# A change to a kernel

A Trainium2 kernel in raw Bass. Each change is traced through the code before it is run; then its result is given, and at the end why.

## The inputs

The reference program's inputs, by name, type and shape:

~~~text
x: float32 [64, 256, 256]
ctx_768: float32 [64, 77, 192]
L0_xattn_Wq: float32 [256, 512]
L0_xattn_Wk: float32 [192, 512]
L0_xattn_Wv: float32 [192, 512]
L0_xattn_Wo: float32 [512, 256]
L0_xattn_bo: float32 [256]
L0_ffn_sim_matrix: float32 [256, 16]
L0_ffn_gates: float32 [16]
L0_ffn_q_proj: float32 [16, 256, 64]
L0_ffn_k_proj: float32 [16, 256, 64]
L0_ffn_v_proj: float32 [16, 256, 64]
L0_ffn_o_proj: float32 [16, 64, 256]
~~~

## The kernel

This version passes the check below. Parts that the changes do not touch are left out, as marked.

~~~python
import concourse.bass as bass
from concourse import mybir
from concourse.alu_op_type import AluOpType as ALU
from contextlib import ExitStack
F32 = mybir.dt.float32
F32R = mybir.dt.float32r
U32 = mybir.dt.uint32
ACT = mybir.ActivationFunctionType
AX = mybir.AxisListType
def xattn_moe_kernel(nc, x, ctx_in, Wq, Wk, Wv, Wo, bo, sim_matrix, gates, q_proj, k_proj, v_proj, o_proj, out, rw_dram):
    B, T, C = x.shape
    NC, DC = ctx_in.shape[1:]
    P = 128
    NT = T // P
    CC = C // P
    INNER = Wq.shape[1]
    D = 64
    H = INNER // D
    HC = INNER // P
    GB = 3
    GROUPS = (B + GB - 1) // GB
    KEYS = GB * NC
    KP = KEYS + KEYS % 2
    TK = KP // 2
    HN = H * NC
    PC = (HN + P - 1) // P
    REST = HN - (PC - 1) * P
# ... lines 28 to 36 left out
    A_ORDER = ("E0", "S0", "S1", "S2", "S3", "E1", "E2", "PT0", "PT1", "PT2", "E3", "M1", "XT", "M2", "M3", "Y", "L1", "L2")
    A_BANKS = 3
    JOBS = ({"E0": ("k", 3), "E1": ("g", 5), "E2": ("v", 0), "E3": ("g", 6), "M1": ("g", 7), "M2": ("v", 1), "L1": ("u", 0),
             "L2": ("u", 1)},
            {"E0": ("v", 2), "E1": ("u", 2), "E2": ("u", 3), "E3": ("u", 4), "M1": ("u", 5), "M2": ("v", 3), "M3": ("ct", 0),
             "L1": ("u", 6), "L2": ("u", 7)},
            {"E0": ("k", 0), "E1": ("k", 1), "E2": ("g", 0), "E3": ("g", 1), "M1": ("g", 2), "M2": ("k", 2), "L1": ("g", 3),
             "L2": ("g", 4)})
# ... lines 45 to 52 stand in the diff
    C_QK, C_S, C_PT, C_PV = 0, 1, 2, 3
    assert B_FILLS % B_BANKS == 0
# ... lines 55 to 64 left out
    def at(per_batch, n, which):
        return per_batch * n + which + 1
    def on(n):
        return 0 <= n < B
    def job(i, slot):
        if slot not in JOBS[i % 3] or i < -1:
            return None
# ... lines 72 to 79 stand in the diff
                if b * NC < k1 and (b + 1) * NC > k0]
    def first_rows(f):
        pieces = []
        for b, j0, j1, row in u_rows(f):
# ... lines 84 to 88 left out
    FIRST_Dblock = 6
    first_stores = [1] * H + [len(first_rows(f)) + sum(b > 0 for b, *rest in u_rows(f)) for f in range(H)]
    def first_stored(before):
        return [16 * sum(first_stores[s] for s in range(before) if s % FIRST_Dblock == k) for k in range(FIRST_Dblock)]
    es = ExitStack()
    with es:
# ... lines 95 to 98 left out
        def sem(name):
            return es.enter_context(nc.semaphore(name))
# ... lines 101 to 119 left out
        x2_tiles = [x2_first, *[late_tiles[:, k * NT * C:(k + 1) * NT * C].rearrange("p (t c) -> p t c", t=NT) for k in range(2)]]
# ... lines 121 to 128 left out
        ct = sb("ct", [TK, 2, 2 * P])
        xT = split("xT", [P, CC, T])
# ... lines 131 to 133 left out
        draft = sb("draft", [P, 2, 4 * C], F32R)
# ... lines 135 to 139 left out
        pT = [w_[:, :].rearrange("p (a b) -> p a b", a=PC) for w_ in (pT_hi, pT_lo)]
# ... lines 141 to 170 left out
        p2T = [mixs[1][:, 2 * k:2 * k + 2, :].rearrange("p a b -> p (a b)")[:, 0:3 * P].rearrange("p (a b) -> p a b", a=3)
# ... lines 172 to 177 stand in the diff
        def bank_a(slot):
            return banks_a[A_ORDER.index(slot) % A_BANKS]
        def first_bank(kind, f):
            return banks_a[OPENING.index((kind, f)) % A_BANKS]
        def bank_job(gm, kind, f):
            if kind == "ct":
# ... lines 184 to 196 stand in the diff
            return banks_c[{C_QK: 1, C_S: 0, C_PT: 1, C_PV: 0}[fill]]
        bank_rT, bank_y2 = banks_c[0], banks_c[1]
        xt_fill, xt_hi, xt_evac = sem("xt_fill"), sem("xt_hi"), sem("xt_evac")
        s_fill = sem("s_fill")
        pt_fill, pt_hi, pt_evac = sem("pt_fill"), sem("pt_hi"), sem("pt_evac")
        y_fill, y_evac = sem("y_fill"), sem("y_evac")
        ct_fill, ct_hi, ct_evac = sem("ct_fill"), sem("ct_hi"), sem("ct_evac")
        kv_fill, kv_hi, kv_evac = sem("kv_fill"), sem("kv_hi"), sem("kv_evac")
# ... lines 205 to 211 stand in the diff
        rT_fill, y2_fill, y2_evac = sem("rT_fill"), sem("y2_fill"), sem("y2_evac")
        c_fill, c_hi, c_evac = sem("c_fill"), sem("c_hi"), sem("c_evac")
        x_in, ct_in, y_out = sem("x_in"), sem("ct_in"), sem("y_out")
        ln_stats = [sem(f"ln_stats{k}") for k in (1, 2)]
        ln_var = [sem(f"ln_var{k}") for k in (1, 2)]
        ln_pow = [sem(f"ln_pow{k}") for k in (1, 2)]
        ln_done = [sem(f"ln_done{k}") for k in (1, 2)]
        rn_step = sem("rn_step")
        xb_ready = sem("xb_ready")
        s_max_ready, p_exp, p_sum_ready, p_ready = sem("s_max_ready"), sem("p_exp"), sem("p_sum_ready"), sem("p_ready")
        top_ready, idx_ready = sem("top_ready"), sem("idx_ready")
        pool_step = sem("pool_step")
        g_ready, e_ready, w_ready, w_sum_ready = sem("g_ready"), sem("e_ready"), sem("w_ready"), sem("w_sum_ready")
        rw_ready, qkv_ready, v2_ready = sem("rw_ready"), sem("qkv_ready"), sem("v2_ready")
# ... lines 226 to 228 left out
        consts, wt_in, wt_hi, wt_ready = sem("consts"), [sem(f"wt_in{k}") for k in range(3)], sem("wt_hi"), sem("wt_ready")
# ... lines 230 to 284 left out
                            wo2_rows[:, k * EP // 2:(k + 1) * EP // 2, :], EP // 2) for k in range(2)],
# ... lines 286 to 292 stand in the diff
        block = es.enter_context(nc.Block())
        @block.sync
        def _(sp):
            def load_x(n):
                if n:
                    sp.wait_ge(xb_ready, at(1, n - 1, 0))
                    sp.wait_ge(ln_done[0], at(NT, n - 1, NT - 1))
                sp.dma_start(xt[:, :, :], x[n, :, :].rearrange("(t p) c -> p t c", p=P)).then_inc(x_in, 16)
            def load_ctx(gm):
                if gm:
                    sp.wait_ge(ct_fill, at(1, gm - 1, 0))
                rows = ctx_in[GB * gm:min(GB * gm + GB, B), :, :].rearrange("b k d -> (b k) d")
                for k in range(2):
                    keys = slice(k * TK, min((k + 1) * TK, rows.shape[0]))
                    count = keys.stop - keys.start
                    if count > 0:
                        sp.dma_start(ct[0:count, k, 0:DC], rows[keys, :]).then_inc(ct_in, 16)
# ... lines 310 to 322 stand in the diff
                        sp.dma_start(uo[p0:p0 + count, chunk, :, :].rearrange("p l c -> p (l c)").bitcast(F32),
                                     src[row:row + count, e * 2 * C:(e + 1) * 2 * C].bitcast(F32)).then_inc(out_sem, 16)
                for b, k0, k1, row in u_rows(f):
                    if gm or b:
                        sp.dma_start(u_dram[gm, b, :, :].rearrange("(h k) x -> k h x", h=H)[k0:k1, 2 * hc:2 * hc + 2, :],
                                     src[row:row + k1 - k0, :].bitcast(F32).rearrange("p (h x) -> p h x", h=2)
                                     ).then_inc(out_sem, 16)
# ... lines 330 to 337 stand in the diff
                sp.wait_ge(s_fill, at(2 * NT, n - 1, 3))
                sp.dma_start(gq[:, :, :, :, :].rearrange("p a b c d -> p (a b c d)").bitcast(F32), g_dram[gm, b, :, :]).then_inc(g_in, 16)
# ... lines 340 to 347 stand in the diff
                sp.wait_ge(y_fill, at(1, n - 1, 0))
                full = (PC - 1) * P
                sp.dma_start(uo[:, 0:PC - 1, :, :].rearrange("p a b c -> p a (b c)").bitcast(F32),
# ... lines 351 to 353 left out
            def store(n):
                sp.wait_ge(y2_evac, at(1, n, 0))
                sp.dma_start(out[n, :, :].rearrange("(t p) c -> p t c", p=P), y[:, :, :]).then_inc(y_out, 16)
            load_ctx(0)
            def load_weights(pieces):
                for k in pieces:
                    if k >= SLOTS:
                        sp.wait_ge(wt_ready, max(p for p in range(k) if STAGE[p] == STAGE[k]) + 1)
                    for view, src in PIECES[k][0]:
                        sp.dma_start(view(stage[STAGE[k]]), src).then_inc(wt_in[STAGE[k]], 16)
# ... lines 364 to 370 left out
            sp.dma_start(bo_all[:, :], bo.partition_broadcast(P)).then_inc(small_in, 16)
            def step(i):
                def turn(slot):
                    if job(i, slot):
                        gm, kind, f = job(i, slot)
                        if kind == "g":
                            store_g(gm, f)
                        elif kind == "u":
                            store_u(gm, f)
                def weights(at_step, *pieces):
                    if i == at_step:
                        load_weights(pieces)
                if i % 3 == 2 and i // 3 + 3 < GROUPS:
# ... lines 384 to 419 stand in the diff
        @block.tensor
        def _(pe):
            def product(dst, lhs, rhs, start=True, stop=True):
                nc.tensor.matmul(dst, lhs[1], rhs[0], start=start, stop=False)
                nc.tensor.matmul(dst, lhs[0], rhs[1], start=False, stop=False)
                return nc.tensor.matmul(dst, lhs[0], rhs[0], start=False, stop=stop)
            def part(pair, *at_):
                return [t[at_] for t in pair]
            def freed(slot, i):
                for back in range(A_BANKS, 3 * len(A_ORDER), A_BANKS):
                    place = A_ORDER.index(slot) - back
                    held, at_step = A_ORDER[place % len(A_ORDER)], i + place // len(A_ORDER)
                    if held[:2] == "PT":
# ... lines 433 to 458 stand in the diff
                if kind == "ct":
# ... lines 460 to 476 left out
            def weights(n, piece):
                if n == 0:
                    pe.wait_ge(wt_ready, piece + 1)
            def a_xT(n):
                pe.wait_ge(ln_done[0], at(NT, n, NT - 1))
                for cc in range(CC):
                    for t in range(NT):
                        last = nc.tensor.transpose(bank_xt(n)[:, cc * T + t * P:cc * T + (t + 1) * P],
                                                   xn[:, t, cc * P:(cc + 1) * P], ident[:, :])
                last.then_inc(xt_fill, 1)
# ... lines 487 to 492 left out
                        last = nc.tensor.transpose(bank_job(gm, "ct", 0)[:, k * KP + tile * TK:k * KP + tile * TK + count],
                                                   ct[0:count, tile, k * P:(k + 1) * P], ident[0:count, 0:count])
# ... lines 495 to 510 left out
            def j_g(gm, f):
                hc, cc = f // 2, f % 2
# ... lines 513 to 520 left out
            def j_u(gm, f):
                hc, tile = f // 2, f % 2
# ... lines 523 to 530 left out
            def a_s(n, j):
                half, t = j // 2, j % 2
                if j == 0:
                    pe.wait_ge(xt_evac, at(1, n, 0))
                    if n:
                        pe.wait_ge(g_in, 16 * n)
                    else:
                        pe.wait_ge(g_evac, at(H, 0, H - 1))
                for cc in range(CC):
                    last = product(bank_s(n, j)[:, 0:HB * NC].rearrange("p (a b) -> p a b", a=2),
                                   part(xT, slice(None), cc, slice(t * P, (t + 1) * P)),
                                   [gq[:, 2 * half:2 * half + 2, cc, k, :] for k in range(2)], cc == 0, cc == CC - 1)
                last.then_inc(s_fill, 1)
            def a_pT(n, k):
                if k == 0:
                    pe.wait_ge(p_ready, at(2, n, 1))
                for t, chunk in ([(0, c) for c in range(PC - 1)], [(t, PC - 1) for t in range(NT)], [(1, c) for c in range(PC - 1)])[k]:
                    rows, col = (REST, t) if chunk == PC - 1 else (P, chunk)
                    last = nc.tensor.transpose(bank_pt(n, k)[0:rows, col * P:(col + 1) * P],
                                               probs[:, t, chunk * P:chunk * P + rows], ident[:, :])
                last.then_inc(pt_fill, 1)
            def a_y(n, t):
                if t == 0:
# ... lines 554 to 567 stand in the diff
                    last.then_inc(y_fill, 1)
# ... lines 569 to 653 left out
            for k, (kind, f) in enumerate(OPENING):
# ... lines 655 to 667 left out
                    j_g(0, f)
# ... lines 669 to 684 stand in the diff
                def fill(slot, n, fn, *k):
                    if on(n):
                        freed(slot, i)
                        fn(n, *k)
                def turn(slot):
# ... lines 690 to 703 left out
                turn("E0")
# ... lines 705 to 735 stand in the diff
                do(now, b_qkv, 1)
                turn("M3")
                do(now, b_qkv, 2)
# ... lines 739 to 751 left out
        def _(act):
            copy = ACT.Copy
            def split_weights(k):
                hi = PIECES[k][1]
                act.wait_ge(wt_in[STAGE[k]], 16 * loads_before(k))
                nc.scalar.activation(hi, stage[STAGE[k]][:, 0:hi.shape[1]], copy).then_inc(wt_hi, 1)
# ... lines 758 to 762 left out
            def a_xT(n):
                act.wait_ge(xt_fill, at(1, n, 0))
                nc.scalar.activation(xT[0][:, :, :].rearrange("p a b -> p (a b)"), bank_xt(n)[:, :], copy).then_inc(xt_hi, 1)
# ... lines 766 to 779 left out
            def j_k(gm, hc):
                act.wait_ge(kv_fill, at(H, gm, hc))
                if hc >= 2:
                    act.wait_ge(g_fill, at(H, gm, 2 * hc - 3))
                elif gm == 0:
                    act.wait_ge(pad_done, 4)
                else:
                    act.wait_ge(u_fill, at(H, gm - 1, 2 * hc + 5))
                stacks(bank_job(gm, "k", hc), hc % 2, keys)
            def j_v(gm, hc):
                act.wait_ge(kv_fill, at(H, gm, HC + hc))
                if hc < 2:
                    act.wait_ge(g_fill, at(H, gm, 2 * hc + 5))
# ... lines 793 to 810 stand in the diff
                if f >= FIRST_Dblock:
                    act.wait_ge(first_out[slot], first_stored(f)[slot])
                src = bank_job(0, "g", f)[:, 0:2 * KP].rearrange("p (h x) -> p h x", h=2)
                nc.scalar.activation(gq[:, f // 2, f % 2, 0, :].rearrange("p (h k) -> p h k", h=2), src[:, :, 0:NC], copy)
# ... lines 815 to 825 stand in the diff
                    dst = first_dblock[slot][0:TK, :]
                dst = dst.rearrange("p (h l c) -> p l h c", h=2, l=2)
                nc.scalar.activation(dst[:, 0], bank_job(gm, "u", f)[0:TK, :].rearrange("p (h c) -> p h c", h=2), copy).then_inc(u_hi, 1)
            def a_exp(n, j):
                half, t = j // 2, j % 2
                act.wait_ge(s_max_ready, at(2 * NT, n, j))
                for k in range(HB):
                    h = half * HB + k
                    last = nc.scalar.activation(probs[:, t, h * NC:(h + 1) * NC], bank_s(n, j)[:, k * NC:(k + 1) * NC], ACT.Exp,
                                                bias=s_max[:, j, k:k + 1], accum_out=p_sum[:, half, 0, t, k:k + 1])
                last.then_inc(p_exp, 1)
            def a_pT(n, k):
# ... lines 838 to 867 left out
            def ln1_b(n):
                if n:
                    act.wait_ge(xt_fill, at(1, n - 1, 0))
                    act.wait_ge(pt_fill, at(3, n - 1, 2))
                ln_b(0, n, xt, xn)
# ... lines 873 to 878 stand in the diff
            def c_part(n, fill, dst, src):
# ... lines 880 to 893 left out
                                         accum_out=p2_sum[:, 0, t:t + 1]).then_inc(p2_exp, 1)
# ... lines 895 to 900 stand in the diff
                if n:
# ... lines 902 to 905 left out
            def c_rw(n):
# ... lines 907 to 919 left out
            for kind, f in OPENING:
# ... lines 921 to 930 left out
                    j_g(0, f)
# ... lines 932 to 949 stand in the diff
                def turn(slot):
                    if job(i, slot):
                        gm, kind, f = job(i, slot)
# ... lines 953 to 960 left out
                        else:
# ... lines 962 to 1000 stand in the diff
                do(now, b_first, 0)
                do(before, c_pT)
                do(now, b_first, 1)
                turn("L1")
                do(before, c_pv)
                do(before, c_mix, 0)
# ... lines 1007 to 1019 stand in the diff
        def _(dve):
# ... lines 1021 to 1029 left out
            def split_weights(k):
                dve.wait_ge(wt_hi, k + 1 if k < CC else k + 1 - CC)
                for lo, hi, rows, cols in PIECES[k][2]:
                    last = V.tensor_tensor(lo, stage[STAGE[k]][rows, cols], hi.bitcast(F32), ALU.subtract)
                last.then_inc(wt_ready, 1)
# ... lines 1035 to 1058 left out
            def ln1_a(n):
                dve.wait_ge(x_in, 16 * (n + 1))
                ln_a(0, n, xt)
# ... lines 1062 to 1076 left out
            def a_xT(n):
                hi, lo = flat(xT, slice(None), slice(None), slice(None))
                dve.wait_ge(xt_hi, at(1, n, 0))
                V.tensor_tensor(lo, bank_xt(n)[:, :], hi.bitcast(F32), ALU.subtract).then_inc(xt_evac, 1)
# ... lines 1081 to 1095 left out
            def j_v(gm, hc):
                dve.wait_ge(kv_hi, at(H, gm, HC + hc))
                stacks(bank_job(gm, "v", hc), hc % 2, keys)
            def first_g(f):
# ... lines 1100 to 1103 left out
                V.tensor_tensor(dst[:, 1, :, 1:GB], src[:, :, NC:KEYS].rearrange("p h (b k) -> p h b k", b=GB - 1),
                                dst[:, 0, :, 1:GB].bitcast(F32), ALU.subtract).then_inc(g_evac, 1)
            def j_g(gm, f):
                dve.wait_ge(g_hi, at(H, gm, f))
                if gm == 0:
# ... lines 1109 to 1121 stand in the diff
                dve.wait_ge(s_fill, at(2 * NT, n, j))
                V.tensor_reduce(s_max[:, j, :], bank_s(n, j)[:, 0:HB * NC].rearrange("p (a b) -> p a b", a=HB), AX.X, ALU.max,
                                negate=True).then_inc(s_max_ready, 1)
            def a_psum(n, half):
                dve.wait_ge(p_exp, at(2 * NT, n, 2 * half + 1))
                if n:
                    dve.wait_ge(p_ready, at(2, n - 1, half))
                V.reciprocal(p_sum[:, half, 1, :, :], p_sum[:, half, 0, :, :]).then_inc(p_sum_ready, 1)
            def a_pT(n, k):
# ... lines 1131 to 1134 left out
                else:
                    cols = slice(k // 2 * P, (k // 2 + 1) * P)
                    V.tensor_tensor(pT[1][:, 0:PC - 1, cols], bank_pt(n, k)[:, :].rearrange("p (a b) -> p a b", a=PC - 1),
                                    pT[0][:, 0:PC - 1, cols].bitcast(F32), ALU.subtract).then_inc(pt_evac, 1)
# ... lines 1139 to 1145 stand in the diff
                V.tensor_tensor(x2T[1][:, :, t * P:(t + 1) * P], bank_b(B_XT + t)[:, 0:CC * P].rearrange("p (a b) -> p a b", a=CC),
                                x2T[0].bitcast(F32)[:, :, t * P:(t + 1) * P], ALU.subtract).then_inc(b_evac, 1)
# ... lines 1148 to 1213 left out
            def c_y(n):
                dve.wait_ge(y2_fill, at(1, n, 0))
# ... lines 1216 to 1222 stand in the diff
                def turn(slot):
                    if job(i, slot):
                        gm, kind, f = job(i, slot)
# ... lines 1226 to 1233 left out
                        else:
# ... lines 1235 to 1291 stand in the diff
                do(before, c_pT)
                do(now, b_qkv, 2)
                do(now, b_qkv, 3)
                do(before, c_mix, 0)
                do(before, c_mix, 1)
                turn("L1")
                do(now, b_qkv, 4)
# ... lines 1299 to 1311 stand in the diff
            def sim_sums():
# ... lines 1313 to 1330 left out
            for kind, f in OPENING:
# ... lines 1332 to 1349 left out
                    j_g(0, f)
# ... lines 1351 to 1365 stand in the diff
                step(i)
        @block.gpsimd
        def _(pool):
# ... lines 1369 to 1384 left out
            def power(n, k):
                pool.wait_ge(ln_var[k], at(k + 2, n, k + 1))
                m = (k + 1) * NT
                src = pow_in[k][:, :, :].rearrange("p a b -> p (a b)")[:, 0:m]
                dst = pow_out[k][:, :, :].rearrange("p a b -> p (a b)")[:, 0:m]
                if n:
                    pool.wait_ge(ln_done[k], at(NT, n - 1, NT - 1))
                    if k == 1:
                        pool.wait_ge(rn_step, at(3, n - 1, 0))
                G.tensor_tensor(dst, src, expo[:, 0:m], ALU.pow).then_inc(ln_pow[k], 1)
                pool.wait_ge(ln_pow[k], at(1, n, 0))
                G.tensor_tensor(shift[k][:, :], minus[k][:, :], pow_out[k][:, 0, :], ALU.mult).then_inc(ln_shift[k], 1)
# ... lines 1397 to 1444 left out
            def c_v(n):
                pool.wait_ge(qkv_ready, at(NT, n, NT - 1))
                if n:
                    pool.wait_ge(y2_fill, at(1, n - 1, 0))
# ... lines 1449 to 1453 left out
            def a_p(n, half):
                pool.wait_ge(p_sum_ready, at(2, n, half))
                part = probs[:, :, half * HB * NC:(half + 1) * HB * NC].rearrange("p t (h k) -> p t h k", h=HB)
# ... lines 1457 to 1476 stand in the diff
                do(now, b_route_1)
                do(now, b_route_2)
                do(now, b_w)
                do(now, b_rw)
                do(nxt, a_xb)
            power(0, 0)
            a_xb(0)
            pool.wait_ge(sim_norm, 2)
# ... lines 1485 to 1490 stand in the diff
        'L0_ffn_gates', 'L0_ffn_q_proj', 'L0_ffn_k_proj', 'L0_ffn_v_proj', 'L0_ffn_o_proj']
# ... lines 1492 to 1509 left out
~~~

## The check

Each version is built for the chip and then run in the instruction-level simulator with its race detector on. The run must end, and the outputs must be finite and agree with the reference within bounds. A version can fail by a data race, a semaphore race, a deadlock, NaN or inf, wrong values, a read of memory that it has not written, or a refusal by the build. The simulator fills memory that was never written with NaN and refuses most reads of bytes that still belong to an earlier tile.

## Change 1, to the kernel above

~~~diff
--- before.py
+++ after.py
@@ -45,8 +45,8 @@
     SLOT = {job: slot for jobs in JOBS for slot, job in jobs.items()}
     OPENING = (("ct", 0), ("k", 0), ("k", 1), ("g", 0), ("g", 1), ("xT", 0), ("k", 2), ("g", 2), ("g", 3), ("k", 3), ("g", 4),
                ("g", 5), ("v", 0), ("g", 6), ("g", 7), ("s", 0), ("s", 1), ("v", 1), ("s", 2), ("s", 3), ("u", 0), ("u", 1),
-               ("v", 2), ("u", 2), ("u", 3), ("pT", 0), ("pT", 1), ("v", 3), ("pT", 2), ("u", 4), ("u", 5), ("u", 6), ("u", 7),
-               ("ct", 1), ("y", 0))
+               ("v", 2), ("u", 2), ("u", 3), ("pT", 0), ("pT", 1), ("v", 3), ("pT", 2), ("u", 4), ("u", 5), ("xT", 1), ("u", 6),
+               ("u", 7), ("ct", 1), ("s", 4), ("s", 5), ("s", 6), ("s", 7))
     assert len(A_ORDER) % A_BANKS == 0
     B_XT, B_QKV = 0, 2
     B_FILLS, B_BANKS = B_QKV + NT * EP, 3
@@ -72,8 +72,23 @@
         kind, f = JOBS[i % 3][slot]
         gm = i // 3 + (2 if kind == "ct" or i % 3 == 2 else 1)
         return (gm, kind, f) if 1 <= gm < GROUPS else None
-    def stored(gm):
-        return 16 * (H // 2 + H) * (gm - 1)
+    DRAFT = {"E1": 0, "E2": 2, "E3": 3, "M1": 1, "L1": 0, "L2": 1}
+    FIRST_USE = (0, 1, 4, 5)
+    def step_of(gm, kind, f):
+        r = [SLOT[kind, f] in jobs and jobs[SLOT[kind, f]] == (kind, f) for jobs in JOBS].index(True)
+        return 3 * (gm - 1) + r if r < 2 else 3 * (gm - 2) + 2
+    def stored(draft_k, i, slot, itself):
+        count = 0
+        for at_step in range(-1, i + 1):
+            for s in A_ORDER:
+                if at_step == i and s == slot and not itself:
+                    return count
+                if DRAFT.get(s) == draft_k and job(at_step, s):
+                    gm, kind, f = job(at_step, s)
+                    count += {"g": 16, "u": 16 * len(u_rows(f))}.get(kind, 0)
+                if at_step == i and s == slot:
+                    return count
+        return count
     def u_rows(f):
         k0, k1 = (0, TK) if f % 2 == 0 else (TK, KEYS)
         return [(b, max(k0 - b * NC, 0), min(k1 - b * NC, NC), max(b * NC - k0, 0)) for b in range(GB)
@@ -172,6 +187,7 @@
                for k in range(2)]
         first_dblock = [draft[:, 0, :], draft[:, 1, :], *[mixs[k][:, j * EP // 2:(j + 1) * EP // 2, :].rearrange("p a b -> p (a b)")
                                                           for k in range(2) for j in range(2)]]
+        dblock = [first_dblock[k] for k in FIRST_USE]
         banks_a = [es.enter_context(nc.psum_tensor(f"bank_a{k}", [P, 512], F32)) for k in range(A_BANKS)]
         banks_b = [es.enter_context(nc.psum_tensor(f"bank_b{k}", [P, 512], F32)) for k in range(B_BANKS)]
         banks_c = [es.enter_context(nc.psum_tensor(f"bank_c{k}", [P, 512], F32)) for k in range(2)]
@@ -184,13 +200,11 @@
                 return first_bank(kind, gm) if gm < 2 else bank_a(SLOT[kind, f])
             return bank_a(SLOT[kind, f]) if gm else first_bank(kind, f)
         def bank_xt(n):
-            return bank_a("XT") if n else first_bank("xT", 0)
+            return bank_a("XT") if n > 1 else first_bank("xT", n)
         def bank_s(n, j):
-            return bank_a(f"S{j}") if n else first_bank("s", j)
+            return bank_a(f"S{j}") if n > 1 else first_bank("s", 2 * NT * n + j)
         def bank_pt(n, k):
             return bank_a(f"PT{k}") if n else first_bank("pT", k)
-        def bank_y(n):
-            return bank_a("Y") if n else first_bank("y", 0)
         def bank_b(fill):
             return banks_b[fill % B_BANKS]
         def bank_c(fill):
@@ -205,7 +219,7 @@
         g_fill, g_hi, g_evac = sem("g_fill"), sem("g_hi"), sem("g_evac")
         u_fill, u_hi, u_evac = sem("u_fill"), sem("u_hi"), sem("u_evac")
         g_in, u_in = sem("g_in"), sem("u_in")
-        draft_out = [sem(f"draft_out{k}") for k in range(2)]
+        draft_out = [sem(f"draft_out{k}") for k in range(4)]
         first_out = [sem(f"first_out{k}") for k in range(FIRST_Dblock)]
         wq_fill, wq_hi = sem("wq_fill"), sem("wq_hi")
         b_fill, b_hi, b_evac = sem("b_fill"), sem("b_hi"), sem("b_evac")
@@ -286,7 +300,7 @@
         ]
         W_K, W_Q, W_V, W_O, W_QKV, W_O2 = 0, 2, 3, 5, (7, 9, 11, 13), 15
         assert len(PIECES) == W_O2 + 1 and all(piece[1] is None or piece[1].shape[1] <= SP_COLS for piece in PIECES)
-        STAGE = (0, 1, 2, 0, 1, 2, 0, 1, 2, 0, 1, 2, 1, 2, 1, 1)
+        STAGE = (0, 1, 2, 0, 1, 2, 0, 1, 2, 0, 1, 2, 1, 1, 1, 1)
         def loads_before(piece):
             return sum(len(PIECES[k][0]) for k in range(piece + 1) if STAGE[k] == STAGE[piece])
         SPLIT_AFTER = {("k", 1): (W_V,), ("k", 2): (W_O - 1, W_O)}
@@ -310,13 +324,14 @@
                         sp.dma_start(ct[0:count, k, DC:2 * P], rows[keys, P:DC]).then_inc(ct_in, 16)
             def store_g(gm, f):
                 sp.wait_ge(g_evac, at(H, gm, f))
-                b0, src, out_sem = (0, draft[:, f % 2, :], draft_out[f % 2]) if gm else (1, first_dblock[f % FIRST_Dblock], first_out[f % FIRST_Dblock])
+                at_k = DRAFT[SLOT["g", f]]
+                b0, src, out_sem = (0, dblock[at_k], draft_out[at_k]) if gm else (1, first_dblock[f % FIRST_Dblock], first_out[f % FIRST_Dblock])
                 sp.dma_start(g_dram[gm, b0:GB, :, f * 4 * NC:(f + 1) * 4 * NC].rearrange("b p x -> p b x"),
                              src[:, b0 * 4 * NC:GB * 4 * NC].bitcast(F32).rearrange("p (b x) -> p b x", x=4 * NC)
                              ).then_inc(out_sem, 16)
             def store_u(gm, f):
-                hc, slot = f // 2, (H + f) % FIRST_Dblock
-                src, out_sem = (draft[:, f % 2, :], draft_out[f % 2]) if gm else (first_dblock[slot], first_out[slot])
+                hc, slot, at_k = f // 2, (H + f) % FIRST_Dblock, DRAFT[SLOT["u", f]]
+                src, out_sem = (dblock[at_k], draft_out[at_k]) if gm else (first_dblock[slot], first_out[slot])
                 sp.wait_ge(u_evac, at(H, gm, f))
                 if gm == 0:
                     for e, row, chunk, p0, count in first_rows(f):
@@ -330,8 +345,9 @@
             def load_g(n):
                 gm, b = n // GB, n % GB
                 if gm:
-                    for k in range(2):
-                        sp.wait_ge(draft_out[k], stored(gm) + 16 * (H // 2))
+                    for k in range(4):
+                        if stored(k, step_of(gm, "g", H - 1), SLOT["g", H - 1], True):
+                            sp.wait_ge(draft_out[k], stored(k, step_of(gm, "g", H - 1), SLOT["g", H - 1], True))
                 else:
                     for k in range(FIRST_Dblock):
                         sp.wait_ge(first_out[k], first_stored(H)[k])
@@ -340,8 +356,8 @@
             def load_u(n):
                 gm, b = n // GB, n % GB
                 if gm:
-                    for k in range(2):
-                        sp.wait_ge(draft_out[k], stored(gm + 1))
+                    for k in range(4):
+                        sp.wait_ge(draft_out[k], stored(k, step_of(gm, "u", H - 1), SLOT["u", H - 1], True))
                 else:
                     for k in range(FIRST_Dblock):
                         sp.wait_ge(first_out[k], first_stored(2 * H)[k])
@@ -384,36 +400,34 @@
                     load_ctx(i // 3 + 3)
                 if i % 3 == 2 and on(i + 1) and i + 1 > 0:
                     load_u(i + 1)
-                turn("E0")
-                weights(1, 15)
-                if on(i + 2) and i + 2 > 0:
+                if on(i + 2) and i + 2 > 1:
                     load_g(i + 2)
-                weights(-1, 9)
-                weights(0, 12)
+                weights(0, 11)
                 turn("E1")
-                weights(0, 13)
+                weights(1, 14)
                 if on(i - 2):
                     store(i - 2)
                 turn("E2")
+                weights(0, 12)
                 turn("E3")
-                weights(-1, 10)
+                weights(1, 15)
                 turn("M1")
-                weights(-1, 11)
-                weights(0, 14)
-                turn("M2")
+                weights(-1, 9)
                 if i % 3 != 1 and on(i + 2):
                     load_u(i + 2)
                 if on(i + 3):
                     load_x(i + 3)
+                weights(-1, 10)
+                weights(0, 13)
                 turn("L1")
                 turn("L2")
             for f in range(H):
                 store_g(0, f)
             load_x(1)
+            load_g(1)
             for f in range(H):
                 store_u(0, f)
-                if f == 3:
-                    load_weights(range(6, 9))
+            load_weights(range(6, 9))
             for i in range(-1, B + 2):
                 step(i)
             sp.wait_ge(y_out, 16 * B)
@@ -433,26 +447,24 @@
                         if on(at_step + 1) and at_step >= 0:
                             return pe.wait_ge(pt_evac, at(3, at_step + 1, int(held[2])))
                     elif held == "Y":
-                        if on(at_step + 1) and at_step >= 0:
+                        if on(at_step + 1):
                             return pe.wait_ge(y_evac, at(1, at_step + 1, 0))
                     elif held == "XT":
-                        if on(at_step + 2) and at_step >= -1:
+                        if on(at_step + 2) and at_step >= 0:
                             return pe.wait_ge(xt_evac, at(1, at_step + 2, 0))
                     elif held[0] == "S":
-                        if on(at_step + 1) and at_step >= 0:
+                        if on(at_step + 1) and at_step >= 1:
                             return pe.wait_ge(p_exp, at(2 * NT, at_step + 1, int(held[1])))
                     elif job(at_step, held):
                         return taken(*job(at_step, held))
                 return first_taken(*[held for held in OPENING if first_bank(*held) is bank_a(slot)][-1])
             def first_taken(kind, f):
                 if kind == "xT":
-                    pe.wait_ge(xt_evac, at(1, 0, 0))
+                    pe.wait_ge(xt_evac, at(1, f, 0))
                 elif kind == "s":
-                    pe.wait_ge(p_exp, at(2 * NT, 0, f))
+                    pe.wait_ge(p_exp, at(2 * NT, f // (2 * NT), f % (2 * NT)))
                 elif kind == "pT":
                     pe.wait_ge(pt_evac, at(3, 0, f))
-                elif kind == "y":
-                    pe.wait_ge(y_evac, at(1, 0, 0))
                 else:
                     taken(f if kind == "ct" else 0, kind, f)
             def taken(gm, kind, f):
@@ -554,14 +566,14 @@
                     if n:
                         pe.wait_ge(u_in, 32 * n)
                     else:
-                        for k in range(FIRST_Dblock):
-                            pe.wait_ge(first_out[k], first_stored(2 * H)[k])
+                        for s in range(H, 2 * H, 2):
+                            pe.wait_ge(first_out[s % FIRST_Dblock], first_stored(s + 1)[s % FIRST_Dblock])
                     pe.wait_ge(pt_evac, at(3, n, 1))
                 else:
                     pe.wait_ge(pt_evac, at(3, n, 2))
                 for chunk in range(PC):
                     rows = slice(0, REST if chunk == PC - 1 else P)
-                    last = product(bank_y(n)[:, t * C:(t + 1) * C],
+                    last = product(bank_a("Y")[:, t * C:(t + 1) * C],
                                    [w_[rows, chunk, t * P:(t + 1) * P] for w_ in pT],
                                    [uo[rows, chunk, k, :] for k in range(2)], chunk == 0, chunk == PC - 1)
                 if t == NT - 1:
@@ -669,16 +681,14 @@
                 elif kind == "u":
                     j_u(0, f)
                 elif kind == "xT":
-                    a_xT(0)
+                    a_xT(f)
                 elif kind == "s":
-                    a_s(0, f)
-                elif kind == "pT":
+                    a_s(f // (2 * NT), f % (2 * NT))
+                else:
                     a_pT(0, f)
-                else:
-                    a_y(0, 0)
-                    a_y(0, 1)
             def step(i):
-                nxt, ahead, now, before, earlier = i + 2, i + 1 or -1, i, i - 1, i - 2
+                nxt, ahead, now, before, earlier = i + 2, i + 1, i, i - 1, i - 2
+                normed, rows, probs_of = [n if n >= start else -1 for n, start in ((nxt, 2), (ahead, 2), (ahead, 1))]
                 def do(n, fn, *k):
                     if on(n):
                         fn(n, *k)
@@ -705,31 +715,31 @@
                 do(before, c_rT)
                 do(before, b_qkv, 7)
                 do(earlier, c_y, 0)
-                fill("S0", ahead, a_s, 0)
+                fill("S0", rows, a_s, 0)
                 do(before, b_qkv, 8)
-                fill("S1", ahead, a_s, 1)
+                fill("S1", rows, a_s, 1)
                 do(earlier, c_y, 1)
                 do(before, b_qkv, 9)
-                fill("S2", ahead, a_s, 2)
+                fill("S2", rows, a_s, 2)
                 do(before, b_qkv, 10)
-                fill("S3", ahead, a_s, 3)
+                fill("S3", rows, a_s, 3)
                 do(earlier, c_y, 2)
                 do(before, b_qkv, 11)
                 turn("E1")
                 do(earlier, c_y, 3)
                 turn("E2")
                 do(before, b_qkv, 12)
-                fill("PT0", ahead, a_pT, 0)
-                fill("PT1", ahead, a_pT, 1)
+                fill("PT0", probs_of, a_pT, 0)
+                fill("PT1", probs_of, a_pT, 1)
                 do(before, b_qkv, 13)
-                fill("PT2", ahead, a_pT, 2)
+                fill("PT2", probs_of, a_pT, 2)
                 do(before, b_qkv, 14)
                 turn("E3")
                 do(before, b_qkv, 15)
                 do(now, b_xT, 0)
                 do(now, b_xT, 1)
                 turn("M1")
-                fill("XT", nxt, a_xT)
+                fill("XT", normed, a_xT)
                 turn("M2")
                 do(before, c_qk)
                 do(now, b_qkv, 0)
@@ -793,18 +803,24 @@
                 else:
                     act.wait_ge(u_fill, at(H, gm, 2 * hc - 3))
                 stacks(bank_job(gm, "v", hc), hc % 2, keys)
+            def draft_free(gm, kind, f):
+                i, slot = step_of(gm, kind, f), SLOT[kind, f]
+                at_k = DRAFT[slot]
+                if stored(at_k, i, slot, False):
+                    act.wait_ge(draft_out[at_k], stored(at_k, i, slot, False))
+                else:
+                    act.wait_ge(first_out[FIRST_USE[at_k]], first_stored(2 * H)[FIRST_USE[at_k]])
+                if at_k >= 2 and on(i - 2):
+                    act.wait_ge(y2_fill, at(1, i - 2, 0))
+                return dblock[at_k]
             def j_g(gm, f):
-                slot = f % 2
                 act.wait_ge(g_fill, at(H, gm, f))
                 if gm == 0:
                     first_g(f)
                     return
-                if gm == 1 and f < 2:
-                    act.wait_ge(first_out[slot], first_stored(2 * H)[slot])
-                if gm > 1 or f >= 2:
-                    act.wait_ge(draft_out[slot], stored(gm) + 16 * (f // 2))
+                to = draft_free(gm, "g", f)
                 src = bank_job(gm, "g", f)[:, 0:2 * KP].rearrange("p (h x) -> p h x", h=2)[:, :, 0:KEYS]
-                dst = draft[:, slot, 0:GB * 4 * NC].rearrange("p (b l h k) -> p l h b k", b=GB, l=2, h=2)
+                dst = to[:, 0:GB * 4 * NC].rearrange("p (b l h k) -> p l h b k", b=GB, l=2, h=2)
                 nc.scalar.activation(dst[:, 0], src.rearrange("p h (b k) -> p h b k", b=GB), copy).then_inc(g_hi, 1)
             def first_g(f):
                 slot = f % FIRST_Dblock
@@ -815,11 +831,9 @@
                 dst = first_dblock[slot][:, 0:GB * 4 * NC].rearrange("p (b l h k) -> p l h b k", b=GB, l=2, h=2)
                 nc.scalar.activation(dst[:, 0, :, 1:GB], src[:, :, NC:KEYS].rearrange("p h (b k) -> p h b k", b=GB - 1), copy).then_inc(g_hi, 1)
             def j_u(gm, f):
-                slot = f % 2
                 act.wait_ge(u_fill, at(H, gm, f))
                 if gm:
-                    act.wait_ge(draft_out[slot], stored(gm) + 16 * (H // 2) + 32 * (f // 2))
-                    dst = draft[0:TK, slot, :]
+                    dst = draft_free(gm, "u", f)[0:TK, :]
                 else:
                     slot = (H + f) % FIRST_Dblock
                     act.wait_ge(first_out[slot], first_stored(H + f)[slot])
@@ -873,6 +887,8 @@
             def ln2_b(n):
                 if n:
                     act.wait_ge(b_fill, b_at(n - 1, B_XT + 1))
+                else:
+                    act.wait_ge(wt_ready, 9 + 1)
                 if n > 1:
                     act.wait_ge(mix_lo, at(4, n - 2, 1))
                 ln_b(1, n, x2_tiles[n % 3], x2n)
@@ -895,6 +911,7 @@
             def c_pT(n):
                 if n:
                     act.wait_ge(y2_fill, at(1, n - 1, 0))
+                act.wait_ge(draft_out[2], stored(2, n + 1, "E2", True))
                 c_part(n, C_PT, p2T[0][:, :, :].rearrange("p a b -> p (a b)"), bank_c(C_PT)[:, 0:3 * P])
             def c_rT(n):
                 act.wait_ge(rT_fill, at(1, n, 0))
@@ -932,18 +949,21 @@
                 elif kind == "u":
                     j_u(0, f)
                 elif kind == "xT":
-                    a_xT(0)
+                    a_xT(f)
                 elif kind == "s":
-                    a_exp(0, f)
+                    a_exp(f // (2 * NT), f % (2 * NT))
                 elif kind == "pT":
                     a_pT(0, f)
+                    if f == 2:
+                        ln1_b(1)
                 for k in SPLIT_AFTER.get((kind, f), ()):
                     split_weights(k)
                 if (kind, f) == ("k", 3):
                     act.wait_ge(small_in, 48)
                     nc.scalar.activation(half_e[:, :], sig[:, :], ACT.Exp, scale=-1.0).then_inc(sig_step, 1)
             def step(i):
-                nxt, ahead, now, before, earlier = i + 2, i + 1 or -1, i, i - 1, i - 2
+                nxt, ahead, now, before, earlier = i + 2, i + 1, i, i - 1, i - 2
+                normed, rows, probs_of = [n if n >= start else -1 for n, start in ((nxt, 2), (ahead, 2), (ahead, 1))]
                 def do(n, fn, *k):
                     if on(n):
                         fn(n, *k)
@@ -962,39 +982,41 @@
                             j_u(gm, f)
                 turn("E0")
                 do(before, c_rT)
-                do(ahead, a_exp, 0)
-                do(ahead, a_exp, 1)
-                do(ahead, a_exp, 2)
-                do(ahead, a_exp, 3)
-                if i == -1:
-                    split_weights(6)
+                do(rows, a_exp, 0)
+                do(rows, a_exp, 1)
+                do(rows, a_exp, 2)
+                do(rows, a_exp, 3)
+                if i == 0:
+                    split_weights(9)
+                do(now, ln2_b)
+                turn("E1")
+                if i == 0:
+                    split_weights(10)
+                if i == 1:
+                    split_weights(14)
+                turn("E2")
+                do(probs_of, a_pT, 0)
+                do(probs_of, a_pT, 1)
+                do(before, c_rw)
+                do(probs_of, a_pT, 2)
                 if i == 0:
                     split_weights(11)
-                do(now, ln2_b)
-                turn("E1")
+                do(normed, ln1_b)
+                turn("E3")
                 if i == 1:
                     split_weights(15)
-                turn("E2")
-                do(ahead, a_pT, 0)
-                do(ahead, a_pT, 1)
-                do(before, c_rw)
-                do(ahead, a_pT, 2)
-                if i == -1:
-                    split_weights(7)
-                if i == 0:
-                    split_weights(12)
-                do(nxt, ln1_b)
-                turn("E3")
                 do(now, b_xT, 0)
                 do(now, b_xT, 1)
                 turn("M1")
                 if i == -1:
-                    split_weights(8)
+                    split_weights(6)
                 if i == 0:
-                    split_weights(13)
-                do(nxt, a_xT)
+                    split_weights(12)
+                do(normed, a_xT)
                 do(before, c_qk)
                 turn("M2")
+                if i == -1:
+                    split_weights(7)
                 do(before, c_exp)
                 do(now, b_exp)
                 turn("M3")
@@ -1007,13 +1029,11 @@
                 do(before, c_mix, 1)
                 do(before, c_mix, 2)
                 do(before, c_mix, 3)
-                if i == -1:
-                    split_weights(9)
                 if i == 0:
-                    split_weights(14)
+                    split_weights(13)
                 turn("L2")
                 if i == -1:
-                    split_weights(10)
+                    split_weights(8)
             for i in range(-1, B + 2):
                 step(i)
         @block.vector
@@ -1109,13 +1129,12 @@
                     first_g(f)
                     return
                 src = bank_job(gm, "g", f)[:, 0:2 * KP].rearrange("p (h x) -> p h x", h=2)[:, :, 0:KEYS]
-                dst = draft[:, f % 2, 0:GB * 4 * NC].rearrange("p (b l h k) -> p l h b k", b=GB, l=2, h=2)
+                dst = dblock[DRAFT[SLOT["g", f]]][:, 0:GB * 4 * NC].rearrange("p (b l h k) -> p l h b k", b=GB, l=2, h=2)
                 V.tensor_tensor(dst[:, 1], src.rearrange("p h (b k) -> p h b k", b=GB), dst[:, 0].bitcast(F32),
                                 ALU.subtract).then_inc(g_evac, 1)
             def j_u(gm, f):
-                slot = f % 2
                 dve.wait_ge(u_hi, at(H, gm, f))
-                dst = (draft[0:TK, slot, :] if gm else first_dblock[(H + f) % FIRST_Dblock][0:TK, :]).rearrange("p (h l c) -> p l h c", h=2, l=2)
+                dst = (dblock[DRAFT[SLOT["u", f]]] if gm else first_dblock[(H + f) % FIRST_Dblock])[0:TK, :].rearrange("p (h l c) -> p l h c", h=2, l=2)
                 V.tensor_tensor(dst[:, 1], bank_job(gm, "u", f)[0:TK, :].rearrange("p (h c) -> p h c", h=2), dst[:, 0].bitcast(F32),
                                 ALU.subtract).then_inc(u_evac, 1)
             def a_s(n, j):
@@ -1139,7 +1158,7 @@
             def a_y(n):
                 dve.wait_ge(y_fill, at(1, n, 0))
                 dve.wait_ge(xb_ready, at(1, n, 0))
-                V.tensor_tensor(x2_tiles[n % 3][:, :, :].rearrange("p a b -> p (a b)"), bank_y(n)[:, :],
+                V.tensor_tensor(x2_tiles[n % 3][:, :, :].rearrange("p a b -> p (a b)"), bank_a("Y")[:, :],
                                 xb[:, :, :].rearrange("p a b -> p (a b)"), ALU.add).then_inc(y_evac, 1)
             def b_xT(n, t):
                 dve.wait_ge(b_hi, at(NT, n, t))
@@ -1216,7 +1235,8 @@
                 V.tensor_tensor(y[:, :, :].rearrange("p a b -> p (a b)"), bank_y2[:, :],
                                 x2_tiles[n % 3][:, :, :].rearrange("p a b -> p (a b)"), ALU.add).then_inc(y2_evac, 1)
             def step(i):
-                nxt, ahead, now, before, earlier = i + 2, i + 1 or -1, i, i - 1, i - 2
+                nxt, ahead, now, before, earlier = i + 2, i + 1, i, i - 1, i - 2
+                normed, rows, probs_of = [n if n >= start else -1 for n, start in ((nxt, 2), (ahead, 2), (ahead, 1))]
                 def do(n, fn, *k):
                     if on(n):
                         fn(n, *k)
@@ -1235,57 +1255,59 @@
                             j_u(gm, f)
                 do(before, b_qkv, 6)
                 turn("E0")
+                if i == 0:
+                    split_weights(9)
                 do(before, b_qkv, 7)
-                do(ahead, a_s, 0)
+                do(rows, a_s, 0)
                 do(now, ln2_a)
                 do(before, b_qkv, 8)
-                do(ahead, a_s, 1)
+                do(rows, a_s, 1)
                 do(before, b_qkv, 9)
-                do(ahead, a_s, 2)
+                do(rows, a_s, 2)
                 do(before, b_qkv, 10)
-                do(ahead, a_psum, 0)
-                do(ahead, a_s, 3)
+                do(rows, a_psum, 0)
+                do(rows, a_s, 3)
                 do(now, b_norm, 0)
-                do(nxt, ln1_a)
+                do(normed, ln1_a)
                 do(now, b_norm, 1)
-                do(ahead, a_psum, 1)
+                do(rows, a_psum, 1)
                 do(now, b_norm, 2)
-                if i == -1:
-                    split_weights(6)
-                if i == 0:
-                    split_weights(11)
                 do(before, b_qkv, 11)
                 turn("E1")
+                if i == 0:
+                    split_weights(10)
                 if i == 1:
-                    split_weights(15)
+                    split_weights(14)
                 do(earlier, c_y)
                 do(before, b_qkv, 12)
                 turn("E2")
-                do(ahead, a_pT, 0)
-                do(ahead, a_pT, 1)
+                do(probs_of, a_pT, 0)
+                do(probs_of, a_pT, 1)
                 do(before, b_qkv, 13)
-                do(ahead, a_pT, 2)
-                if i == -1:
-                    split_weights(7)
+                do(probs_of, a_pT, 2)
                 if i == 0:
-                    split_weights(12)
+                    split_weights(11)
                 do(before, b_qkv, 14)
                 do(before, b_qkv, 15)
                 turn("E3")
+                if i == 1:
+                    split_weights(15)
                 do(now, b_xT, 0)
                 do(now, b_xT, 1)
                 turn("M1")
                 if i == -1:
-                    split_weights(8)
+                    split_weights(6)
                 if i == 0:
-                    split_weights(13)
-                do(nxt, a_xT)
+                    split_weights(12)
+                do(normed, a_xT)
                 do(now, b_top)
                 do(before, c_qk)
                 do(now, b_index)
                 do(before, c_s)
                 do(before, c_p)
                 turn("M2")
+                if i == -1:
+                    split_weights(7)
                 do(now, b_wsum)
                 do(ahead, a_y)
                 turn("M3")
@@ -1299,13 +1321,11 @@
                 do(before, c_mix, 2)
                 do(before, c_mix, 3)
                 do(now, b_qkv, 5)
-                if i == -1:
-                    split_weights(9)
                 if i == 0:
-                    split_weights(14)
+                    split_weights(13)
                 turn("L2")
                 if i == -1:
-                    split_weights(10)
+                    split_weights(8)
             def sim_squares():
                 dve.wait_ge(small_in, 48)
                 V.tensor_tensor(sim_sq[:, :, :], sim_raw[:, :, :], sim_raw[:, :, :], ALU.mult).then_inc(sim_step, 1)
@@ -1351,15 +1371,17 @@
                 elif kind == "u":
                     j_u(0, f)
                 elif kind == "xT":
-                    a_xT(0)
+                    a_xT(f)
                 elif kind == "s":
-                    a_s(0, f)
-                elif kind == "pT":
+                    a_s(f // (2 * NT), f % (2 * NT))
+                else:
                     a_pT(0, f)
-                else:
-                    a_y(0)
+                    if f == 1:
+                        ln1_a(1)
                 if (kind, f) in (("s", 2), ("u", 0)):
                     a_psum(0, 0 if kind == "s" else 1)
+                if (kind, f) in (("s", 6), ("s", 7)):
+                    a_psum(1, f - 6)
                 for k in SPLIT_AFTER.get((kind, f), ()):
                     split_weights(k)
             for i in range(-1, B + 2):
@@ -1457,20 +1479,23 @@
                 G.tensor_tensor(part, part, p_sum[:, half, 1, :, :].unsqueeze(3).to_broadcast([P, NT, HB, NC]),
                                 ALU.mult).then_inc(p_ready, 1)
             def c_mix(n, j):
+                if j == 2:
+                    pool.wait_ge(draft_out[3], stored(3, n + 1, "E3", True))
                 pool.wait_ge(mix_hi, at(4, n, j))
                 G.tensor_tensor(mixs[1][:, 2 * j:2 * j + 2, :], mix[:, 2 * j:2 * j + 2, :],
                                 mixs[0].bitcast(F32)[:, 2 * j:2 * j + 2, :], ALU.subtract).then_inc(mix_lo, 1)
             def step(i):
-                nxt, ahead, now, before, earlier = i + 2, i + 1 or -1, i, i - 1, i - 2
+                nxt, ahead, now, before, earlier = i + 2, i + 1, i, i - 1, i - 2
+                normed, rows, probs_of = [n if n >= start else -1 for n, start in ((nxt, 2), (ahead, 2), (ahead, 1))]
                 def do(n, fn, *k):
                     if on(n):
                         fn(n, *k)
                 for j in range(4):
                     do(earlier, c_mix, j)
                 do(now, power, 1)
-                do(ahead, a_p, 0)
-                do(ahead, a_p, 1)
-                do(nxt, power, 0)
+                do(rows, a_p, 0)
+                do(rows, a_p, 1)
+                do(normed, power, 0)
                 do(before, b_sum, 0)
                 do(before, b_sum, 1)
                 do(before, c_v)
@@ -1485,6 +1510,9 @@
             G.tensor_tensor(sim_n[:, :], sim_n[:, :], expo[:, NT:NT + 1].to_broadcast([P, E]), ALU.pow).then_inc(sim_norm, 1)
             a_p(0, 0)
             a_p(0, 1)
+            power(1, 0)
+            a_p(1, 0)
+            a_p(1, 1)
             for i in range(-1, B + 2):
                 step(i)
 _INS = ['x', 'ctx_768', 'L0_xattn_Wq', 'L0_xattn_Wk', 'L0_xattn_Wv', 'L0_xattn_Wo', 'L0_xattn_bo', 'L0_ffn_sim_matrix',
~~~

### Trace

1. Hunks in order.
- `OPENING` gains `("xT",1)` and `s4..s7`, and loses `("y",0)`.
- `DRAFT`, `FIRST_USE`, `step_of` and a new `stored` are added; `dblock` is four blocks.
- `bank_xt` and `bank_s` change, and `bank_y` goes.
- `draft_out` grows to 4 semaphores, and `STAGE[13]` goes 2→1.
- SP stores, `load_g`, `load_u`, the weight order and an early `load_g(1)` change.
- PE `freed`, `first_taken`, the `a_y` waits and step subjects change.
- ACT gets `draft_free`, a `wt_ready` wait in `ln2_b`, a `draft_out[2]` wait in `c_pT`, and moved splits.
- DVE and Pool get matching order changes; `c_mix` waits on `draft_out[3]`.

2. Opening banks. The list has 39 entries: xT1 is 31, ct1 is 34, and s4..s7 are 35..38. Banks by index mod 3: s4→2, s5→0, s6→1, s7→2. The last holders are s5, s6 and s7. At i=-1, E0 (bank 0) finds no Y, S or job behind it, so `freed` falls to `first_taken("s",5)`: `p_exp` ≥ at(4,1,1)=6. E1 (bank 2) falls to s7, `p_exp` ≥ 8. The guards agree with the new subjects: S runs for ahead ≥ 2 (`at_step >= 1`), XT for nxt ≥ 2 (`at_step >= 0`), PT for ahead ≥ 1, Y for ahead ≥ 0. The opening loop's own wait before each fill is left out.

3. Is batch 1's attention ordered in the opening?
- SP runs `load_x(1)`, then `load_g(1)`, which waits `s_fill` ≥ 4 and the g part of `first_out`. No s0..s3 fill needs a u store, so SP holding back u stores makes no cycle.
- DVE runs `ln1_a(1)` after pT1. ACT runs `ln1_b(1)` after pT2, with `xt_fill` ≥ 1 and `pt_fill` ≥ 3. Pool runs `power(1,0)` after `a_p(0,1)`.
- PE xT1 waits `ln_done[0]` ≥ 4. `a_s(1,0)` waits `xt_evac` ≥ 2 and `g_in` ≥ 16.
- `probs` is rewritten by `a_exp(1,0)` only after PE's pT2; the Trainium skill's tensor engine page says matmuls start and complete in program order, so `s_fill` 5 implies those reads ended.
- `a_psum(1,0)` after s6 waits `p_exp` 6, and `a_psum(1,1)` after s7 waits 8. Both counts come from scores DVE has already reduced.

4. Does a later step repeat or skip a batch? At i=-1, rows, probs_of and normed are -1, and `a_y(0)` runs. At i=0, pT(1), ln1(2), xT(2) and `a_y(1)` run. At i=1, s(2), pT(2) and xT(3) run. Each batch is made once, and Pool's guards match.

5. `a_y(0)` waits only for s=8,10,12,14, i.e. slots 2,4,0,2. Are odd u tiles missing? Odd f starts at key TK, about 1.5·NC, so it contains no row of batch 0. Even tiles hold all of `uo` for batch 0. What else relied on the removed waits? Blocks 2 and 3 lie in `mixs[0]`; u7 reads slot 3. `load_u(1)` on SP still waits `first_stored(2 * H)` for all six, PE waits `u_in` 32 for `a_y(1)` in step 0, and `mixs[0]` is written for batch 0 only in step 1. That chain closes it.

6. Draft blocks. `dblock[2]` and `[3]` are `mixs[1][:,0:4]` and `[:,4:8]`; sixteen qkv fills over NT=2 give EP=8. At i=-1, E2 (g0) has stored 0 and waits `first_out[4]`; E3 (g1) waits `first_out[5]`; M1 (g2) and L1 (g3) wait `first_out[1]` and `[0]`. At i=0, E1 (g5) waits `draft_out[0]` ≥ 16. At i=1, E2 (u3) waits 16 on `draft_out[2]`.
A middle trip, i=3: `y2_fill` ≥ at(1,1,0)=2 is demanded, and PE finishes `c_y(1,3)` before `turn("E2")`, so it can be met.

7. Can batch i-1's overlay hit an unfinished store? `p2T` occupies `mixs[1][:,0:4]`; ACT's `c_pT(n)` waits `stored(2, n + 1, "E2", True)`. Pool's halves j=0,1 follow that via `mix_hi`. Halves j=2,3 lie in block 3, and `if j == 2` waits `stored(3, n + 1, "E3", True)`. Could a later store satisfy those counts early? The next E2/E3 store needs `draft_free`, hence `y2_fill(n)`, hence `mix_lo(n)`, so it starts after the wait is passed.

8. Readback counts. `step_of(1,"g",7)`=0. Through M1 of step 0 the stores are k0: g3, g5 (32), k1: g4, g2, g7 (48), k2: g0 (16), k3: g1, g6 (32). `load_g(3)` is issued at step 1, after them. u0 shares `draft_out[0]`, but its ACT write waits 32 first, so its increments cannot stand in. `load_u(3)` is at step 2 after u7 (L2, step 1). SP's removed E0 and M2 turns hold only k and v jobs, which store nothing.

9. Weight chain. `W_O2 + 1 == len(PIECES)` means the constants name last pieces: qkv groups end at 7, 9, 11, 13. SP waits: 9 needs `wt_ready` 7, 10 needs 8, 11 needs 9, 12 needs 11, 13 needs 13, 14 needs 14, 15 needs 15. DVE splits 6 after M1, 7 after M2 and 8 after L2 at i=-1; then 9, 10, 11, 12, 13 in step 0; 14 and 15 in step 1. Every load follows a split already reachable: load 12 sits after E2, split 10 after E1; load 15 after E3, split 14 after E1.

10. Does SP hang ahead of load 13? It first passes `load_u(2)` (`y_fill` 2) and `load_x(3)` (`xb_ready` 3). Pool's `a_xb(2)` follows route work for batch 0; DVE meets split 13 only after `b_qkv` 5. With either expert order, qkv fills 0..5 need at most piece 11, split earlier, so there is no cycle. Piece 13 is split before step 1's fill 6. Piece 15 is split in step 1; `c_y(0)` is in step 2.

11. Stage reuse. Piece 9, the last in stage 0, is now split in step 0, and `ln2_b(0)` gains `wt_ready` ≥ 10, ACT having done split 9 just before and DVE doing it after E0. Stage 2 is now freed earlier, at 11. Which tiles lie over stages is left out.

12. Forecast: no printed line breaks. The riskiest access is the g/u draft in `mixs[1]`; `y2_fill` in `draft_free` and the `draft_out[2]`/`[3]` waits close both directions. What remains is unseen stage overlays and opening waits, where a data race would be the likeliest fault. A pass is expected.

Verdict before the run: it passes the check (chance of passing: 77 in 100).

### Result

The version passed the check. It also gave the right result on a Trainium2 chip.

## Why change 1 passed

A near version deadlocked:

~~~text
DeadlockException: Deadlock detected!
simulate(): machine quiescent with 20 timeline(s) still parked — deadlock:
  Core 0: DVE waits for ACT, ACT waits for SP, SP waits for DVE.
  Core 0: DVE is stuck at I-32302 (TensorTensor, kernel.py:1053): wt_hi (Sem185) is 11 and must be >= 12. ACT I-24427 (Activation, kernel.py:767) would add 1, but ACT is stuck at it; 2 more instructions would add to it.
  Core 0: ACT is stuck at I-244
~~~

From that version to this one:

~~~diff
--- before.py
+++ after.py
@@ -419,7 +419,7 @@
                     load_x(i + 3)
                 weights(-1, 10)
+                weights(0, 13)
                 turn("L1")
                 turn("L2")
-                weights(0, 13)
             for f in range(H):
                 store_g(0, f)
~~~

Every version must break the same loop around weight piece 13. `split_weights(13)` on DVE waits `wt_hi` ≥ 13+1−2 = 12 (`CC` is 2: `bank_xt` holds `CC * T` = 512 columns, T = 256). ACT adds that count only after `wt_in[1]`, that is, after SP has loaded piece 13. In step 0 both ACT and DVE run `split_weights(13)` before `turn("L2")`. SP's `turn("L2")` is `store_u(1, 1)`, which waits `u_evac` ≥ 8+1+1 = 10, an increment made in DVE's `turn("L2")`.

The near version put `weights(0, 13)` after SP's `turn("L2")`: the store waited for DVE's L2, DVE for ACT, ACT for the load behind the store. Its message shows `wt_hi` at 11, which is split 12's count, with 12 wanted, and the ring DVE, ACT, SP. The SP instruction is cut off, so the L2 store is the likely one.

Here `weights(0, 13)` stands before `turn("L1")`. Its own wait, `wt_ready` ≥ 13, is met by split 12 after M1, so the ring is open. The rule, that each engine's stream passes its waits in program order, is borne out by the code and message.

The trace in hindsight. The forecast was right. Steps 9 and 10 decided it: step 9 recounts load 13's wait as `wt_ready` 13, met by split 12, and step 10 asks whether SP hangs ahead of load 13. Step 10 follows `load_u(2)` and `load_x(3)` but never says that the load precedes SP's `turn("L2")`, whose `u_evac` comes after split 13 on DVE; that placement is what the near version lacked, so the closing is partial. Step 10's fill-to-piece map, step 2's opening fill waits and step 11's stage overlays rested on left-out lines; the run settles these doubts for this version.

To carry over. When weight loads move among stores on one DMA-issuing queue, check for each load that no store ahead of it waits on work that another engine does only after consuming that load.
